# A change to a kernel

A Trainium2 kernel in raw Bass. Each change is traced through the code before it is run; then its result is given, and at the end why.

## The inputs

From the reference program:

~~~python
kernel_name = 'mk_gnn_preln_d2_gnn_r64_61bb0b'
~~~

The reference program's inputs, by name, type and shape:

~~~text
x: float32 [10000, 512]
src: int32 [15000]
dst: int32 [15000]
L0_gnn_W_l: float32 [3, 512, 512]
L0_gnn_W_r: float32 [3, 512, 512]
L0_gnn_b: float32 [3, 512]
L0_gnn_ln_g: float32 [3, 512]
L0_gnn_ln_b: float32 [3, 512]
L1_gnn_Ws_self: float32 [3, 512, 512]
L1_gnn_Ws_neigh: float32 [3, 512, 512]
L1_gnn_bs: float32 [3, 512]
~~~

## The kernel

This version passes the check below. Parts that the changes do not touch are left out, as marked.

~~~python
import concourse.bass as bass
from concourse import mybir
from contextlib import ExitStack
F32 = mybir.dt.float32
F32R = mybir.dt.float32r
BF16 = mybir.dt.bfloat16
I32 = mybir.dt.int32
ALU = mybir.AluOpType
ACT = mybir.ActivationFunctionType
AX = mybir.AxisListType
ds = bass.ds
P = 128
LN_EPS = 1e-5
def build_gnn(nc, x, src, dst, W_l, W_r, b0, ln_g, ln_b, Ws_self, Ws_neigh, b1, out):
    N, D = x.shape
    E = src.shape[0]
    KC = D // P
    LA, LB = W_l.shape[0], Ws_self.shape[0]
    L = LA + LB
    QUAD = 4
    NQ = -(-N // (QUAD * P))
    NT = NQ * QUAD
    NP = NT * P
    EP = max(p for p in range(1, P + 1) if E % p == 0)
    EC = E // EP
    CB = max(b for b in range(1, 7) if EC % (2 * b) == 0)
    LG = 8
    EK = -(-E // (P * LG)) * LG
    UNIT = 2 * P
    CH = 2 * (NT + E // UNIT + 1)
    FAR = 1 << 20
    node_tab = nc.dram_tensor("node_tab", (NP, 2), F32, kind="Internal").ap()
    comp_tab = nc.dram_tensor("comp_tab", (P * EK, 2), I32, kind="Internal").ap()
    edge_tab = nc.dram_tensor("edge_tab", (P * CH, 4), F32, kind="Internal").ap()
    H = [nc.dram_tensor(f"h{l}", (NP, D), F32, kind="Internal").ap() for l in range(L)]
    x1_dram = nc.dram_tensor("x1", (NP, D), F32, kind="Internal").ap()
    wp = [nc.dram_tensor(f"wp{l}", (P, 4, KC * D), F32, kind="Internal").ap() for l in range(L)]
    ctx = ExitStack()
    with ctx:
        def sb(name, shape, dt):
            return ctx.enter_context(nc.sbuf_tensor(name, shape, dt))
        def sem(name):
            return ctx.enter_context(nc.semaphore(name))
        banks = [ctx.enter_context(nc.psum_tensor(f"bank{i}", [P, 512], F32)) for i in range(8)]
# ... lines 45 to 58 left out
        eps = sb("eps", [P, 1], F32)
        bias = sb("bias", [P, L, D], F32)
# ... lines 61 to 63 left out
        G = sb("G", [P, QUAD, 2, D], F32)
# ... lines 65 to 68 left out
        OUT = sb("OUT", [P, QUAD, D], F32)
        wtmp, wcen = OUT[:, 0:2, :], OUT[:, 2:4, :]
        W = sb("W", [P, 4, KC, D], F32R)
# ... lines 72 to 85 left out
        Y = sb("Y", [P, QUAD, D], F32)
# ... lines 87 to 122 left out
        X = sb("X", [P, QUAD, KC, P], F32)
        XR = sb("XR", [P, QUAD, D], F32)
        xhi = sb("xhi", [P, 2, KC, P], F32R)
        xlo = sb("xlo", [P, 2, KC, P], F32R)
        vhi = sb("vhi", [P, KC, P], F32R)
        vlo = sb("vlo", [P, KC, P], F32R)
# ... lines 129 to 133 left out
        ymv = sb("ymv", [P, 2, 2], F32)
        ystat = sb("ystat", [P, 2, 4], F32)
        row_in = [X[:, :, :, :].rearrange("p q c k -> p q (c k)"), XR[:, :, :]]
        row_out = G[:, :, :, :].rearrange("p (b a) c d -> p b (a c) d", b=2)
        S = sb("S", [P, QUAD, 2, P], F32R)
        ghi = sb("ghi", [P, 2, D], F32R)
        glo = sb("glo", [P, 2, D], F32R)
        V = sb("V", [P, D], F32)
        XG = sb("XG", [P, 2, D], F32)
        XS = sb("XS", [P, 2, P], F32)
# ... lines 144 to 199 left out
        W_loaded = [sem(f"W_loaded{i}") for i in range(2)]
# ... lines 201 to 213 left out
        y_stats = sem("y_stats")
        y_std = sem("y_std")
# ... lines 216 to 221 left out
        xlo_ready = sem("xlo_ready")
        xr_ready = sem("xr_ready")
        h_ready = sem("h_ready")
        hb_ready = sem("hb_ready")
# ... lines 226 to 236 left out
        v_turned = sem("v_turned")
        vhi_ready = sem("vhi_ready")
        vlo_ready = sem("vlo_ready")
# ... lines 240 to 246 left out
        H_CREDIT = QUAD
        OUT_CREDIT = QUAD
        HB_CREDIT = 2
        S_CREDIT = QUAD
        G_CREDIT = QUAD
        psT = [banks[0], banks[1]]
        psH = [banks[2], banks[3]]
        psV, psVT = banks[4], banks[5]
        block = ctx.enter_context(nc.Block())
        def wait_alone(eng, name, value):
            eng.wait_ge(name, value)
            eng.sem_inc(waits_passed[eng.engine.name], 1)
        def within(value, low, high):
            return nc.s_assert_within(value, low, high,
                                      skip_runtime_bounds_check_because="the tables and loops keep it there")
        def heavy_quads(eng, qh, nh):
            with eng.Fori(0, nh) as h:
                yield within(qh + h, 0, NQ - 1), h
        def quad_before(q):
            return within(q - 1, 0, NQ - 2)
        def first_heavy(eng):
            return (eng.value_load(scal_i[0:1, 0:1], min_val=0, max_val=NQ - 1),
                    eng.value_load(scal_i[0:1, 5:6], min_val=1, max_val=NQ))
        @block.sync
        def _(sp):
            sp.dma_start(src_i[:, :], src.rearrange("(p c) -> p c", p=EP)).then_inc(edges_loaded, 16)
            sp.dma_start(dst_i[:, :], dst.rearrange("(p c) -> p c", p=EP)).then_inc(edges_loaded, 16)
            for l in range(LA):
                sp.dma_start(bias[:, l, :], b0[l, :].partition_broadcast(P)).then_inc(vecs_loaded, 16)
                sp.dma_start(gain[:, l, :], ln_g[l, :].partition_broadcast(P)).then_inc(vecs_loaded, 16)
                sp.dma_start(shift[:, l, :], ln_b[l, :].partition_broadcast(P)).then_inc(vecs_loaded, 16)
            for l in range(LB):
                sp.dma_start(bias[:, LA + l, :], b1[l, :].partition_broadcast(P)).then_inc(vecs_loaded, 16)
            sp.wait_ge(consts_made, 10)
            sp.dma_start(comp_tab.rearrange("(p c) t -> p (c t)", p=P), zeros[:, 0:2 * EK].bitcast(I32)).then_inc(comp_zeroed, 16)
# ... lines 282 to 303 left out
            def load_tile(l, q, j):
                n = (l * NQ + q) * QUAD + j
                wait_alone(sp, h_ready, n + 1)
                if l < LA:
                    if not (l == 0 and isinstance(q, int) and q == 0):
                        wait_alone(sp, xr_ready, n + 1 - QUAD)
                sp.dma_start(X[:, j, :, :], H[l][ds((QUAD * q + j) * P, P), :]
                             .rearrange("p (c k) -> p c k", c=KC)).then_inc(x_loaded[j], 16)
            def load_x1(q, j):
                wait_alone(sp, out_ready, ((L - 1) * NQ + q) * QUAD + j + 1)
                sp.dma_start(XR[:, j, :], x1_dram[ds((QUAD * q + j) * P, P), :]).then_inc(x1_loaded[j], 16)
            def store_tile(l, q, j):
                n = (l * NQ + q) * QUAD + j
                wait_alone(sp, out_ready, n + 1 + OUT_CREDIT)
                sp.dma_start(H[l + 1][ds((QUAD * q + j) * P, P), :], OUT[:, j, :]).then_inc(out_stored[j], 16)
            def store_x1(q, j):
                wait_alone(sp, x1_ready, QUAD * q + j + 1)
                sp.dma_start(x1_dram[ds((QUAD * q + j) * P, P), :], Y[:, j, :]).then_inc(x1_stored[j], 16)
            for l in range(L):
                if l:
                    sp.wait_ge(h_ready, l * NT + H_CREDIT)
                sp.dma_start(W[:, 0:2, :, :].bitcast(F32).rearrange("p m c n -> p m (c n)"), wp[l][:, 0:2, :]).then_inc(W_loaded[0], 16)
                sp.dma_start(W[:, 2:4, :, :].bitcast(F32).rearrange("p m c n -> p m (c n)"), wp[l][:, 2:4, :]).then_inc(W_loaded[1], 16)
                for j in range(QUAD):
                    if l:
# ... lines 329 to 351 left out
        def _(pool):
# ... lines 353 to 358 left out
            nc.gpsimd.memset(ones_row[:, :], 1.0).then_inc(consts_made, 1)
            nc.gpsimd.memset(eps[:, :], LN_EPS).then_inc(consts_made, 1)
            nc.gpsimd.memset(ctab[:, :, :], 0.0).then_inc(consts_made, 1)
            nc.gpsimd.memset(cnt_pb[:, :], 0.0).then_inc(consts_made, 1)
            pool.wait_ge(comp_placed, 1)
            pool.wait_ge(comp_zeroed, 16)
            def compact(g, b, free):
                if free is not None:
                    wait_alone(pool, comp_stored[b], 16 * CB * free)
                nc.gpsimd.tensor_copy(stage_ci[:, b, :], comp_i[:, ds(g * CB, CB)]).then_inc(comp_staged, 1)
                nc.gpsimd.tensor_copy(stage_ce[:, b, :, :], ends_i[:, ds(g * CB, CB), :]).then_inc(comp_staged, 1)
                wait_alone(pool, comp_staged, 2 * g + 2)
                for c in range(CB):
                    pool.indirect_dma_start(
                        out=comp_tab, out_offset=bass.IndirectOffsetOnAxis(ap=stage_ci[:, b, c:c + 1], axis=0),
                        in_=stage_ce[:, b, c, :], in_offset=None, bounds_check=P * EK - 1,
                        oob_is_err=False).then_inc(comp_stored[b], 16)
            for b in range(2):
                compact(b, b, None)
# ... lines 378 to 400 left out
            def gather_x(i, b, free):
                for j in range(QUAD):
                    t = QUAD * (2 * i + b) + j
                    if free:
                        wait_alone(pool, a_out, t + 1 - 2 * QUAD)
                    nc.gpsimd.tensor_copy(astage[:, QUAD * b + j:QUAD * b + j + 1], pos_read_i[:, ds(t, 1)]).then_inc(a_staged, 1)
                    wait_alone(pool, a_staged, t + 1)
                    pool.indirect_dma_start(
                        out=row_in[b][:, j, :], out_offset=None, in_=x,
                        in_offset=bass.IndirectOffsetOnAxis(ap=astage[:, QUAD * b + j:QUAD * b + j + 1], axis=0)
                        ).then_inc(a_loaded[QUAD * b + j], 16)
# ... lines 412 to 419 left out
            with pool.Fori(0, chunk_groups) as g:
# ... lines 421 to 424 left out
                for c in range(LG):
                    pool.indirect_dma_start(
                        out=edge_tab, out_offset=bass.IndirectOffsetOnAxis(ap=stage_pi[:, c:c + 1], axis=0),
                        in_=stage_pr[:, c, :], in_offset=None, bounds_check=P * CH - 1,
                        oob_is_err=False).then_inc(put_stored, 16)
                wait_alone(pool, put_stored, 16 * LG * (g + 1))
            pool.dma_start(edges_b[:, :, :].rearrange("p c t -> p (c t)"),
# ... lines 432 to 436 left out
            def gather_neighbours(l, q, h, j):
# ... lines 438 to 441 left out
                extra = pool.value_load(unit_i[0:1, 2, ds(t, 1)], min_val=0, max_val=CH // 2)
                wait_alone(pool, glo_ready, hn + 1)
                wait_alone(pool, g_summed, hn + 1)
                nc.gpsimd.tensor_copy(stage_i[:, j, :], edge_row[:, ds(2 * unit, 2)]).then_inc(g_staged, 1)
                nc.gpsimd.tensor_copy(stage_f[:, j, :].rearrange("p (a t) -> p a t", a=2),
                                      edge_dw[:, ds(2 * unit, 2), :]).then_inc(g_staged, 1)
                wait_alone(pool, g_staged, 2 * hn + 2)
                for c in range(2):
                    pool.indirect_dma_start(
                        out=G[:, j, c, :], out_offset=None, in_=H[l],
                        in_offset=bass.IndirectOffsetOnAxis(ap=stage_i[:, j, c:c + 1], axis=0)).then_inc(g_loaded[j], 16)
                for c in range(2):
                    last = nc.gpsimd.tensor_scalar(S[:, j, c, :], iota[:, 0:P], stage_f[:, j, 2 * c:2 * c + 1],
                                                   None, ALU.is_equal)
                last.then_inc(s_built, 1)
                with pool.If(more > 0):
                    with pool.Fori(0, more) as k:
# ... lines 459 to 473 left out
            def gather_x_again(q, j):
                n = QUAD * q + j
                wait_alone(pool, out_ready, (LA - 1) * NT + n + 1)
                with pool.If(q > 0):
                    wait_alone(pool, x1_stored[j], 16 * q)
                nc.gpsimd.tensor_copy(astage[:, j:j + 1], pos_read_i[:, ds(n, 1)]).then_inc(y_staged, 1)
                wait_alone(pool, y_staged, n + 1)
                pool.indirect_dma_start(
                    out=Y[:, j, :], out_offset=None, in_=x,
                    in_offset=bass.IndirectOffsetOnAxis(ap=astage[:, j:j + 1], axis=0)).then_inc(y_loaded[j], 16)
            pool.sem_inc(fin_staged, QUAD)
            def scatter_out(q, j):
                n = QUAD * q + j
                if not isinstance(q, int):
                    n = within(n, 0, NT - 1)
                wait_alone(pool, out_ready, (L - 1) * NT + n + 1 + OUT_CREDIT)
                nc.gpsimd.tensor_copy(astage[:, j:j + 1], pos_node_i[:, ds(n, 1)]).then_inc(fin_staged, 1)
                wait_alone(pool, fin_staged, n + 1 + QUAD)
                pool.indirect_dma_start(
                    out=out, out_offset=bass.IndirectOffsetOnAxis(ap=astage[:, j:j + 1], axis=0),
                    in_=OUT[:, j, :], in_offset=None, bounds_check=N - 1, oob_is_err=False).then_inc(fin_stored[j], 16)
            for l in range(L):
                for j in range(QUAD):
# ... lines 497 to 528 left out
        def _(pe):
# ... lines 530 to 532 left out
            mm(banks[7][0:EP, 0:1], below[0:EP, 0:EP], e_f[:, 5, EC - 1:EC], start=True, stop=True)
            mm(banks[7][:, 2:3], ones[0:EP, :], e_f[:, 5, EC - 1:EC], start=True, stop=True).then_inc(others_based, 1)
            cnt = banks[5][0:NT, 0:2 * P]
            mm(cnt, zeros[:, 0:NT], zeros[:, 0:2 * P], start=True, stop=False, skip_group_check=True)
            with pe.Fori(0, EC // (2 * CB)) as i:
                for b in range(2):
                    pe.wait_ge(cnt_built, 2 * i + b + 1)
                    for c in range(CB):
                        last = mm(cnt, oh_hi[:, b, c, :], oh_lo[:, b, c, :, :].rearrange("p a k -> p (a k)"),
                                  start=False, stop=False, skip_group_check=True)
                    last.then_inc(cnt_used, 1)
            mm(cnt, zeros[:, 0:NT], zeros[:, 0:2 * P], start=False, stop=True, skip_group_check=True).then_inc(cnt_done, 1)
            pe.wait_ge(heavy_counted, 1)
            mm(banks[6][0:NT, 0:1], below[0:NT, 0:NT], nd[:, 6, P - 1:P], start=True, stop=True)
            mm(banks[6][:, 2:3], ones[0:NT, :], nd[:, 6, P - 1:P], start=True, stop=True).then_inc(heavy_based, 1)
            pe.wait_ge(tab_built, 1)
            mm(banks[0][:, 0:NT], nd[:, 8, :], ident[0:NT, 0:NT], start=True, stop=True)
            mm(banks[0][:, P:P + NT], nd[:, 3, :], ident[0:NT, 0:NT], start=True, stop=True).then_inc(qa_turned, 1)
            perm = banks[1][:, 0:2 * NT]
            mm(perm, zeros[:, 0:P], zeros[:, 0:2 * NT], start=True, stop=False, skip_group_check=True)
            with pe.Fori(0, NQ // 2) as i:
                for b in range(2):
                    pe.wait_ge(perm_built, 2 * i + b + 1)
                    for c in range(QUAD):
                        last = mm(perm, perm_oh[:, b, c, 0:P], perm_oh[:, b, c, P:], start=False, stop=False,
                                  skip_group_check=True)
                    last.then_inc(perm_used, 1)
            mm(perm, zeros[:, 0:P], zeros[:, 0:2 * NT], start=False, stop=True, skip_group_check=True).then_inc(perm_done, 1)
            for l in range(L):
                for k in range(8):
                    m, c = k // KC, k % KC
                    if l < LA:
# ... lines 565 to 568 left out
                        for nb in range(KC):
                            last = nc.tensor.transpose(banks[6 + k % 2][:, nb * P:(nb + 1) * P],
                                                       wraw[:, 1 - m, nb, c * P:(c + 1) * P], ident[:, :])
                        last.then_inc(w_turned, 1)
            pe.wait_ge(buck_counted, 1)
            mm(banks[4][:, 0:NT], below[:, :], cnt_pb[:, :], start=True, stop=True)
            mm(banks[4][:, P:P + NT], ones[:, :], cnt_pb[:, :], start=True, stop=True).then_inc(buck_based, 1)
            pe.wait_ge(tables_ready, 1)
            qh, nh = first_heavy(pe)
            extra_all = pe.value_load(scal_i[0:1, 2:3], min_val=0, max_val=E // UNIT + 1)
            pe.sem_inc(h_ready, H_CREDIT)
            pe.sem_inc(g_summed, S_CREDIT)
            pe.sem_inc(xg_used, 1)
            def turn(l, q, j):
                n = (l * NQ + q) * QUAD + j
                pe.wait_ge(x_loaded[j], 16 * (l * NQ + q) + 16)
                pe.wait_ge(xlo_ready, n + 1)
                for c in range(KC):
                    last = nc.tensor.transpose(psT[j % 2][:, c * P:(c + 1) * P], X[:, j, c, :], ident[:, :])
                last.then_inc(xt_ready, 1)
            def sum_neighbours(l, q, h, j):
                t = QUAD * q + j
                hn = QUAD * (l * nh + h) + j
                more = pe.value_load(unit_i[0:1, 1, ds(t, 1)], min_val=0, max_val=E // UNIT)
                extra = pe.value_load(unit_i[0:1, 2, ds(t, 1)], min_val=0, max_val=CH // 2)
                pe.wait_ge(glo_ready, hn + 1 + G_CREDIT)
                pe.wait_ge(s_built, hn + 1)
                for c, part in ((0, ghi), (0, glo), (1, ghi)):
                    mm(psV[:, :], S[:, j, c, :], part[:, c, :], start=c == 0 and part is ghi, stop=False,
                       skip_group_check=True)
                with pe.If(more > 0):
                    with pe.Fori(0, more) as k:
                        e = l * extra_all + extra + k
                        pe.wait_ge(xg_loaded, 32 * e + 32)
                        pe.wait_ge(xs_built, e + 1)
                        for c in range(2):
                            last = mm(psV[:, :], XS[:, c, :], XG[:, c, :], start=False, stop=False, skip_group_check=True)
                        last.then_inc(xg_used, 1)
                mm(psV[:, :], S[:, j, 1, :], glo[:, 1, :], start=False, stop=True,
                   skip_group_check=True).then_inc(g_summed, 1)
            def turn_v(l, h, j):
                pe.wait_ge(v_ready, QUAD * (l * nh + h) + j + 1)
                for c in range(KC):
                    last = nc.tensor.transpose(psVT[:, c * P:(c + 1) * P], V[:, c * P:(c + 1) * P], ident[:, :])
                last.then_inc(v_turned, 1)
            def products(h, hi, lo, w, first, final):
                last = None
                for c in range(KC):
                    mm(h, hi[:, c, :], W[:, w, c, :], start=first and c == 0, stop=False, skip_group_check=True)
                    mm(h, hi[:, c, :], W[:, w + 1, c, :], start=False, stop=False, skip_group_check=True)
                    last = mm(h, lo[:, c, :], W[:, w, c, :], start=False, stop=final and c == KC - 1,
                              skip_group_check=True)
                return last
            def tile(l, q, j, h=None):
                n = (l * NQ + q) * QUAD + j
                if j < QUAD - 1:
                    turn(l, q, j + 1)
                else:
                    with pe.If(q < NQ - 1):
                        turn(l, within(q + 1, 1, NQ - 1), 0)
                pe.wait_ge(xlo_ready, n + 1 + 2)
                pe.wait_ge(hb_ready, n + 1)
                last = products(psH[j % 2][:, :], xhi[:, j % 2], xlo[:, j % 2], 0, True, h is None)
                if h is not None:
                    if j < QUAD - 1:
                        sum_neighbours(l, q, h, j + 1)
                    else:
                        with pe.If(q < NQ - 1):
                            sum_neighbours(l, within(q + 1, 1, NQ - 1), h + 1, 0)
                    pe.wait_ge(W_loaded[1], 16 * (l + 1))
                    pe.wait_ge(vlo_ready, QUAD * (l * nh + h) + j + 1)
                    last = products(psH[j % 2][:, :], vhi, vlo, 2, False, True)
                last.then_inc(h_ready, 1)
                if h is not None:
                    if j < QUAD - 1:
                        turn_v(l, h, j + 1)
                    else:
                        with pe.If(q < NQ - 1):
                            turn_v(l, h + 1, 0)
            for l in range(L):
                turn(l, 0, 0)
                pe.wait_ge(W_loaded[0], 16 * (l + 1))
                with pe.If(qh > 0):
                    with pe.Fori(0, qh) as q:
                        for j in range(QUAD):
                            tile(l, q, j)
                sum_neighbours(l, qh, 0, 0)
                turn_v(l, 0, 0)
                for q, h in heavy_quads(pe, qh, nh):
                    for j in range(QUAD):
                        tile(l, q, j, h)
        @block.scalar
        def _(act):
            for l in range(L):
                for k in range(8):
                    m, c = k // KC, k % KC
                    i = 8 * l + k
                    if l < LA:
                        act.wait_ge(w_turned, i + 1)
                        if i >= 2:
                            act.wait_ge(w_low, i - 1)
                        nc.scalar.activation(wtmp[:, k % 2, :], banks[6 + k % 2][:, :], ACT.Copy,
                                             accum_out=wsum[:, k % 2:k % 2 + 1]).then_inc(w_copied, 1)
                        act.wait_ge(w_centred, i + 1)
                        if l and k == 0:
                            act.wait_ge(wp_stored, 16 * l)
                        nc.scalar.copy(W[:, 2 * m, c, :], wcen[:, k % 2, :]).then_inc(w_high, 1)
                    else:
                        if k == 0:
                            act.wait_ge(w_summed, l + 1)
                            act.wait_ge(wp_stored, 16 * l)
                        nc.scalar.copy(W[:, 2 * m, c, :], wraw[:, 1 - m, c, :]).then_inc(w_high, 1)
            def normalise(i, b, free):
                s = 2 * i + b
                act.wait_ge(a_stats, s + 1)
                nc.scalar.activation(ms[:, b, 0, :], mv[:, b, :, 1], ACT.Sqrt, bias=eps[:, 0:1]).then_inc(a_std, 1)
                act.wait_ge(a_norm, s + 1)
                for j in range(QUAD):
                    if free:
                        act.wait_ge(a_stored[QUAD * b + j], 16 * i)
                    nc.scalar.activation(row_out[:, b, j, :], row_in[b][:, j, :], ACT.Relu, bias=ms[:, b, 2, j:j + 1],
                                         scale=ms[:, b, 1, j:j + 1]).then_inc(a_out, 1)
            for b in range(2):
                normalise(0, b, False)
            with act.Fori(1, NQ // 2) as i:
                for b in range(2):
                    normalise(i, b, True)
            act.wait_ge(tables_ready, 1)
            qh, nh = first_heavy(act)
            act.sem_inc(out_ready, OUT_CREDIT)
            for j in range(QUAD):
                act.sem_inc(out_stored[j], 16)
            def split(l, q, j):
                n = (l * NQ + q) * QUAD + j
                act.wait_ge(xt_ready, n + 1)
                act.wait_ge(h_ready, n + 1 + H_CREDIT - 2)
                nc.scalar.copy(xhi[:, j % 2, :, :].rearrange("p c k -> p (c k)"), psT[j % 2][:, :]).then_inc(xhi_ready, 1)
                if l < LA:
                    act.wait_ge(out_ready, n + 1)
                    nc.scalar.copy(XR[:, j, :], X[:, j, :, :].rearrange("p c k -> p (c k)")).then_inc(xr_ready, 1)
            def weigh(l, q, h, j):
                hq = l * nh + h
                act.wait_ge(g_loaded[j], 32 * hq + 32)
                act.wait_ge(s_built, QUAD * hq + j + 1)
                act.wait_ge(g_summed, QUAD * hq + j + S_CREDIT)
                for c in range(2):
                    nc.scalar.activation(ghi[:, c, :], G[:, j, c, :], ACT.Copy,
                                         scale=stage_f[:, j, 2 * c + 1:2 * c + 2]).then_inc(ghi_ready, 1)
            def normalise_x1(q, j, m):
                act.wait_ge(y_norm, m + 1 + 2)
                act.wait_ge(out_stored[j], 16 * ((LA - 1) * NQ + q) + 16)
                nc.scalar.activation(OUT[:, j, :], Y[:, j, :], ACT.Relu, bias=ystat[:, j % 2, 2:3],
                                     scale=ystat[:, j % 2, 1:2]).then_inc(out_ready, 1)
            def back(l, q, j, n):
                act.wait_ge(hb_ready, n + 1 + HB_CREDIT)
                if l < LA:
                    nc.scalar.activation(SQ, HB[:, j % 2, :], ACT.Square,
                                         accum_out=stat[:, j % 2, 0:1]).then_inc(sq_ready, 1)
                    act.wait_ge(sq_ready, n + 1)
                    nc.scalar.activation(stat[:, j % 2, 1:2], stat[:, j % 2, 0:1], ACT.Sqrt,
                                         bias=eps[:, 0:1], scale=1.0 / D).then_inc(std_ready, 1)
                    if l == LA - 1:
                        m = n - (LA - 1) * NT
                        act.wait_ge(y_stats, m + 1)
                        nc.scalar.activation(ystat[:, j % 2, 0:1], ymv[:, j % 2, 1:2], ACT.Sqrt,
                                             bias=eps[:, 0:1]).then_inc(y_std, 1)
                elif l < L - 1:
                    act.wait_ge(out_stored[j], 16 * (l * NQ + q) + 16)
                    nc.scalar.activation(OUT[:, j, :], HB[:, j % 2, :], ACT.Relu).then_inc(out_ready, 1)
            def tile(l, q, j, h=None):
                if h is not None:
                    act.wait_ge(v_turned, QUAD * (l * nh + h) + j + 1)
                    nc.scalar.copy(vhi[:, :, :].rearrange("p c k -> p (c k)"), psVT[:, :]).then_inc(vhi_ready, 1)
                if j < QUAD - 1:
                    split(l, q, j + 1)
                else:
                    with act.If(q < NQ - 1):
                        split(l, within(q + 1, 1, NQ - 1), 0)
                        if h is not None:
                            weigh(l, within(q + 1, 1, NQ - 1), h + 1, 0)
                if h is not None and j < QUAD - 1:
                    weigh(l, q, h, j + 1)
                if l == LA - 1:
                    if j >= 2:
                        normalise_x1(q, j - 2, QUAD * q + j - 2)
                    else:
                        with act.If(q > 0):
                            normalise_x1(quad_before(q), QUAD + j - 2, QUAD * q + j - 2)
                if l < L - 1:
                    if j:
                        back(l, q, j - 1, (l * NQ + q) * QUAD + j - 1)
                    else:
                        with act.If(q > 0):
                            back(l, quad_before(q), QUAD - 1, (l * NQ + q) * QUAD - 1)
            for l in range(L):
                split(l, 0, 0)
                with act.If(qh > 0):
                    with act.Fori(0, qh) as q:
                        for j in range(QUAD):
                            tile(l, q, j)
                weigh(l, qh, 0, 0)
                for q, h in heavy_quads(act, qh, nh):
                    for j in range(QUAD):
                        tile(l, q, j, h)
                if l == LA - 1:
                    normalise_x1(NQ - 1, QUAD - 2, NT - 2)
                if l < L - 1:
                    back(l, NQ - 1, QUAD - 1, (l + 1) * NT - 1)
                if l == LA - 1:
                    normalise_x1(NQ - 1, QUAD - 1, NT - 1)
        @block.vector
        def _(dve):
            v = nc.vector
            chain = [0]
            def link(ins):
                chain[0] += 1
                ins.then_inc(dve_chain, 1)
                dve.wait_ge(dve_chain, chain[0])
            def bc_in(ap, n):
                return ap.unsqueeze(2).broadcast_to([ap.shape[0], ap.shape[1], n])
            def bc_out(ap, n):
                return ap.unsqueeze(1).broadcast_to([ap.shape[0], n, ap.shape[1]])
            dve.wait_ge(consts_made, 10)
            v.tensor_copy(iota[:, :], iota_i[:, :])
            v.tensor_copy(slot[:, :], slot_i[:, :])
# ... lines 794 to 828 left out
            def count_step(i, b, static):
                if not static:
                    dve.wait_ge(cnt_used, i - 1)
                cols = ds(i * CB, CB)
                v.tensor_tensor(oh_hi[:, b, :, :], bc_out(iota_b[0:EP, 0:NT], CB), bc_in(dhi_b[:, cols], NT), ALU.is_equal)
                v.tensor_tensor(oh_lo[:, b, :, 0, :], bc_out(iota_b[0:EP, :], CB), bc_in(dlo_b[:, cols], P),
                                ALU.is_equal).then_inc(cnt_link, 1)
                dve.wait_ge(cnt_link, i + 1)
                v.tensor_tensor(oh_lo[:, b, :, 1, :], oh_lo[:, b, :, 0, :], bc_in(self_b[:, cols], P),
                                ALU.mult).then_inc(cnt_built, 1)
# ... lines 839 to 915 left out
            for l in range(L):
# ... lines 917 to 920 left out
                for k in range(8):
# ... lines 922 to 932 left out
                    v.tensor_tensor(W[:, 2 * m + 1, c, :], full, W[:, 2 * m, c, :].bitcast(F32),
                                    ALU.subtract).then_inc(w_low, 1)
            def stats(i, b, free):
                s = 2 * i + b
# ... lines 937 to 942 left out
                for j in range(QUAD):
                    last = v.bn_aggr(mv[:, b, j, :], mvb[:, b, j, :])
                last.then_inc(a_stats, 1)
                dve.wait_ge(a_std, s + 1)
                v.reciprocal(ms[:, b, 1, :], ms[:, b, 0, :]).then_inc(a_link, 1)
# ... lines 948 to 968 left out
            def in_buckets(k):
                b = within(k + qh0, 0, NQ - 1)
                v.tensor_tensor(bk_eq[:, :, :], bc_in(iota[:, ds(QUAD * b, QUAD)], EK), bc_out(c_bk, QUAD),
                                ALU.is_equal).then_inc(buck_link, 1)
                return ds(QUAD * b, QUAD), ds(QUAD * b, 1)
# ... lines 974 to 998 left out
            def in_buckets_again(k):
                b = within(k + qh0, 0, NQ - 1)
                v.tensor_tensor(bk_eq[:, :, :], bc_in(iota[:, ds(QUAD * b, QUAD)], EK), bc_out(c_bk, QUAD),
                                ALU.is_equal).then_inc(buck2_link, 1)
                return ds(QUAD * b, QUAD), ds(QUAD * b, 1)
# ... lines 1004 to 1032 left out
            link(v.tensor_scalar(unit_i[0:1, 1, :], units[0:1, :], -1.0, 0.0, ALU.add, ALU.max))
            link(v.tensor_tensor(tot[0:1, :], ucum[0:1, :], iota[0:1, 0:NT], ALU.subtract))
            link(v.tensor_scalar(tot[0:1, :], tot[0:1, :], nsm[0:1, 9:10], 0.0, ALU.add, ALU.max))
            link(v.tensor_copy(unit_i[0:1, 2, :], tot[0:1, :]))
            link(v.tensor_tensor(nsm[0:1, 10:11], tot[0:1, NT - 1:NT], units[0:1, NT - 1:NT], ALU.add))
            link(v.tensor_scalar(nsm[0:1, 10:11], nsm[0:1, 10:11], -1.0, None, ALU.add))
            v.tensor_copy(scal_i[0:1, 2:3], nsm[0:1, 10:11]).then_inc(tables_ready, 1)
            dve.wait_ge(tables_ready, 1)
            qh, nh = first_heavy(dve)
            dve.sem_inc(xlo_ready, 2)
            dve.sem_inc(hb_ready, HB_CREDIT)
            dve.sem_inc(y_link, 3)
            dve.sem_inc(y_norm, 2)
            dve.sem_inc(glo_ready, G_CREDIT)
            dve.sem_inc(ln_chain, 3)
            def split(l, q, j):
                n = (l * NQ + q) * QUAD + j
                dve.wait_ge(xhi_ready, n + 1)
                v.tensor_tensor(xlo[:, j % 2, :, :].rearrange("p c k -> p (c k)"), psT[j % 2][:, :],
                                xhi[:, j % 2, :, :].bitcast(F32).rearrange("p c k -> p (c k)"),
                                ALU.subtract).then_inc(xlo_ready, 1)
            def back(l, q, j, n):
                dve.wait_ge(std_ready, n + 1)
                v.reciprocal(stat[:, j % 2, 2:3], stat[:, j % 2, 1:2]).then_inc(ln_chain, 1)
                dve.wait_ge(ln_chain, 3 * n + 4)
                v.scalar_tensor_tensor(T1, HB[:, j % 2, :], stat[:, j % 2, 2:3], gain[:, l, :],
                                       ALU.mult, ALU.mult).then_inc(ln_chain, 1)
                dve.wait_ge(ln_chain, 3 * n + 5)
                v.tensor_tensor(T2, T1, shift[:, l, :], ALU.add).then_inc(ln_chain, 1)
                dve.wait_ge(ln_chain, 3 * n + 6)
                dve.wait_ge(xr_ready, n + 1)
                if l < LA - 1:
                    dve.wait_ge(out_stored[j], 16 * (l * NQ + q) + 16)
                    v.scalar_tensor_tensor(OUT[:, j, :], T2, 0.0, XR[:, j, :], ALU.max, ALU.add).then_inc(out_ready, 1)
                    return
                m = n - (LA - 1) * NT
                v.scalar_tensor_tensor(T1, T2, 0.0, XR[:, j, :], ALU.max, ALU.add).then_inc(y_link, 1)
                dve.wait_ge(y_link, 3 * m + 4)
                wait_alone(dve, y_loaded[j], 16 * q + 16)
                v.tensor_tensor(Y[:, j, :], Y[:, j, :], T1, ALU.add).then_inc(x1_ready, 1)
                dve.wait_ge(x1_ready, m + 1)
                v.bn_stats(ymvb[:, :], Y[:, j, :]).then_inc(y_link, 1)
                wait_alone(dve, y_link, 3 * m + 5)
                v.bn_aggr(ymv[:, j % 2, :], ymvb[:, :]).then_inc(y_stats, 1)
            def weigh(l, h, j):
                for c in range(2):
                    dve.wait_ge(ghi_ready, 2 * (QUAD * (l * nh + h) + j) + c + 1)
                    last = v.scalar_tensor_tensor(glo[:, c, :], G[:, j, c, :], stage_f[:, j, 2 * c + 1:2 * c + 2],
                                                  ghi[:, c, :].bitcast(F32), ALU.mult, ALU.subtract)
                last.then_inc(glo_ready, 1)
            def complete(l, q, h, j):
                dve.wait_ge(g_summed, QUAD * (l * nh + h) + j + 1 + S_CREDIT)
                dve.wait_ge(x_loaded[j], 16 * (l * NQ + q) + 16)
                v.scalar_tensor_tensor(V[:, :], X[:, j, :, :].rearrange("p c k -> p (c k)"), own[:, ds(QUAD * q + j, 1)],
                                       psV[:, :], ALU.mult, ALU.add).then_inc(v_ready, 1)
            def x1_scale(j, m):
                dve.wait_ge(y_std, m + 1)
                v.reciprocal(ystat[:, j % 2, 1:2], ystat[:, j % 2, 0:1]).then_inc(y_link, 1)
                dve.wait_ge(y_link, 3 * m + 6)
                v.scalar_tensor_tensor(ystat[:, j % 2, 2:3], ymv[:, j % 2, 0:1], -1.0, ystat[:, j % 2, 1:2],
                                       ALU.mult, ALU.mult).then_inc(y_norm, 1)
            def tile(l, q, j, h=None):
                n = (l * NQ + q) * QUAD + j
                if h is not None:
                    hn = QUAD * (l * nh + h) + j
                    dve.wait_ge(vhi_ready, hn + 1)
                    v.tensor_tensor(vlo[:, :, :].rearrange("p c k -> p (c k)"), psVT[:, :],
                                    vhi[:, :, :].bitcast(F32).rearrange("p c k -> p (c k)"),
                                    ALU.subtract).then_inc(vlo_ready, 1)
                if j < QUAD - 1:
                    split(l, q, j + 1)
                else:
                    with dve.If(q < NQ - 1):
                        split(l, within(q + 1, 1, NQ - 1), 0)
                        if h is not None:
                            weigh(l, h + 1, 0)
                if h is not None and j < QUAD - 1:
                    weigh(l, h, j + 1)
                if l < LA:
                    if j:
                        back(l, q, j - 1, (l * NQ + q) * QUAD + j - 1)
                    else:
                        with dve.If(q > 0):
                            back(l, quad_before(q), QUAD - 1, (l * NQ + q) * QUAD - 1)
                if h is not None:
                    if j < QUAD - 1:
                        complete(l, q, h, j + 1)
                    else:
                        with dve.If(q < NQ - 1):
                            complete(l, within(q + 1, 1, NQ - 1), h + 1, 0)
                dve.wait_ge(h_ready, n + 1 + H_CREDIT)
                if LA <= l < L - 1:
                    if l > LA or j >= 2:
                        dve.wait_ge(out_ready, n + 1 + OUT_CREDIT - 2)
                    else:
                        dve.wait_ge(out_ready, n + 1 + OUT_CREDIT - 2)
                v.tensor_tensor(HB[:, j % 2, :], psH[j % 2][:, :], bias[:, l, :], ALU.add).then_inc(hb_ready, 1)
                if l == LA - 1:
                    if j:
                        x1_scale(j - 1, QUAD * q + j - 1)
                    else:
                        with dve.If(q > 0):
                            x1_scale(QUAD - 1, QUAD * q - 1)
                if l == L - 1:
                    dve.wait_ge(hb_ready, n + 1 + HB_CREDIT)
                    wait_alone(dve, x1_loaded[j], 16 * q + 16)
                    with dve.If(q > 0):
                        wait_alone(dve, fin_stored[j], 16 * q)
                    v.tensor_tensor(OUT[:, j, :], HB[:, j % 2, :], XR[:, j, :], ALU.add).then_inc(out_ready, 1)
            for l in range(L):
# ... lines 1143 to 1145 left out
                split(l, 0, 0)
                with dve.If(qh > 0):
                    with dve.Fori(0, qh) as q:
                        for j in range(QUAD):
                            tile(l, q, j)
                weigh(l, 0, 0)
                complete(l, qh, 0, 0)
                for q, h in heavy_quads(dve, qh, nh):
# ... lines 1154 to 1159 left out
_INS = ["x", "src", "dst", "L0_gnn_W_l", "L0_gnn_W_r", "L0_gnn_b", "L0_gnn_ln_g", "L0_gnn_ln_b",
        "L1_gnn_Ws_self", "L1_gnn_Ws_neigh", "L1_gnn_bs"]
def kernel(**inputs):
# ... lines 1163 to 1168 left out
    for name in _INS:
        a = _np.ascontiguousarray(inputs[name])
        arrays[f"in_{name}"] = a
        args.append(nc.dram_tensor(f"in_{name}", a.shape, _mybir.dt.from_np(a.dtype), kind="ExternalInput").ap())
    shape = inputs["x"].shape
    args.append(nc.dram_tensor("out_0", shape, _mybir.dt.float32, kind="ExternalOutput").ap())
# ... lines 1175 to 1178 left out
~~~

## The check

Each version is built for the chip and then run in the instruction-level simulator with its race detector on. The run must end, and the outputs must be finite and agree with the reference within bounds. A version can fail by a data race, a semaphore race, a deadlock, NaN or inf, wrong values, a read of memory that it has not written, or a refusal by the build. The simulator fills memory that was never written with NaN and refuses most reads of bytes that still belong to an earlier tile.

## Change 1, to the kernel above

~~~diff
--- before.py
+++ after.py
@@ -611,15 +611,15 @@
                 for c in range(KC):
                     last = nc.tensor.transpose(psVT[:, c * P:(c + 1) * P], V[:, c * P:(c + 1) * P], ident[:, :])
                 last.then_inc(v_turned, 1)
-            def products(h, hi, lo, w, first, final):
+            def products(h, hi, lo, w, chunks, first, final):
                 last = None
-                for c in range(KC):
+                for c in chunks:
                     mm(h, hi[:, c, :], W[:, w, c, :], start=first and c == 0, stop=False, skip_group_check=True)
                     mm(h, hi[:, c, :], W[:, w + 1, c, :], start=False, stop=False, skip_group_check=True)
                     last = mm(h, lo[:, c, :], W[:, w, c, :], start=False, stop=final and c == KC - 1,
                               skip_group_check=True)
                 return last
-            def tile(l, q, j, h=None):
+            def tile(l, q, j):
                 n = (l * NQ + q) * QUAD + j
                 if j < QUAD - 1:
                     turn(l, q, j + 1)
@@ -628,23 +628,32 @@
                         turn(l, within(q + 1, 1, NQ - 1), 0)
                 pe.wait_ge(xlo_ready, n + 1 + 2)
                 pe.wait_ge(hb_ready, n + 1)
-                last = products(psH[j % 2][:, :], xhi[:, j % 2], xlo[:, j % 2], 0, True, h is None)
-                if h is not None:
-                    if j < QUAD - 1:
-                        sum_neighbours(l, q, h, j + 1)
-                    else:
-                        with pe.If(q < NQ - 1):
-                            sum_neighbours(l, within(q + 1, 1, NQ - 1), h + 1, 0)
-                    pe.wait_ge(W_loaded[1], 16 * (l + 1))
-                    pe.wait_ge(vlo_ready, QUAD * (l * nh + h) + j + 1)
-                    last = products(psH[j % 2][:, :], vhi, vlo, 2, False, True)
-                last.then_inc(h_ready, 1)
-                if h is not None:
-                    if j < QUAD - 1:
-                        turn_v(l, h, j + 1)
-                    else:
-                        with pe.If(q < NQ - 1):
-                            turn_v(l, h + 1, 0)
+                products(psH[j % 2][:, :], xhi[:, j % 2], xlo[:, j % 2], 0, range(KC), True, True).then_inc(h_ready, 1)
+            def heavy_tile(l, q, h, j):
+                n = (l * NQ + q) * QUAD + j
+                acc = psH[j % 2][:, :]
+                pe.wait_ge(xlo_ready, n + 1 + 2)
+                pe.wait_ge(hb_ready, n + 1)
+                products(acc, xhi[:, j % 2], xlo[:, j % 2], 0, range(KC), True, False)
+                if j < QUAD - 1:
+                    turn(l, q, j + 1)
+                else:
+                    with pe.If(q < NQ - 1):
+                        turn(l, within(q + 1, 1, NQ - 1), 0)
+                pe.wait_ge(W_loaded[1], 16 * (l + 1))
+                pe.wait_ge(vlo_ready, QUAD * (l * nh + h) + j + 1)
+                products(acc, vhi, vlo, 2, range(KC // 2), False, False)
+                if j < QUAD - 1:
+                    sum_neighbours(l, q, h, j + 1)
+                else:
+                    with pe.If(q < NQ - 1):
+                        sum_neighbours(l, within(q + 1, 1, NQ - 1), h + 1, 0)
+                products(acc, vhi, vlo, 2, range(KC // 2, KC), False, True).then_inc(h_ready, 1)
+                if j < QUAD - 1:
+                    turn_v(l, h, j + 1)
+                else:
+                    with pe.If(q < NQ - 1):
+                        turn_v(l, h + 1, 0)
             for l in range(L):
                 turn(l, 0, 0)
                 pe.wait_ge(W_loaded[0], 16 * (l + 1))
@@ -656,7 +665,7 @@
                 turn_v(l, 0, 0)
                 for q, h in heavy_quads(pe, qh, nh):
                     for j in range(QUAD):
-                        tile(l, q, j, h)
+                        heavy_tile(l, q, h, j)
         @block.scalar
         def _(act):
             for l in range(L):
@@ -735,31 +744,39 @@
                 elif l < L - 1:
                     act.wait_ge(out_stored[j], 16 * (l * NQ + q) + 16)
                     nc.scalar.activation(OUT[:, j, :], HB[:, j % 2, :], ACT.Relu).then_inc(out_ready, 1)
-            def tile(l, q, j, h=None):
-                if h is not None:
-                    act.wait_ge(v_turned, QUAD * (l * nh + h) + j + 1)
-                    nc.scalar.copy(vhi[:, :, :].rearrange("p c k -> p (c k)"), psVT[:, :]).then_inc(vhi_ready, 1)
+            def split_next(l, q, j):
                 if j < QUAD - 1:
                     split(l, q, j + 1)
                 else:
                     with act.If(q < NQ - 1):
                         split(l, within(q + 1, 1, NQ - 1), 0)
-                        if h is not None:
+            def back_before(l, q, j):
+                if l < L - 1:
+                    if j:
+                        back(l, q, j - 1, (l * NQ + q) * QUAD + j - 1)
+                    else:
+                        with act.If(q > 0):
+                            back(l, quad_before(q), QUAD - 1, (l * NQ + q) * QUAD - 1)
+            def tile(l, q, j, h=None):
+                if h is None:
+                    split_next(l, q, j)
+                else:
+                    act.wait_ge(v_turned, QUAD * (l * nh + h) + j + 1)
+                    nc.scalar.copy(vhi[:, :, :].rearrange("p c k -> p (c k)"), psVT[:, :]).then_inc(vhi_ready, 1)
+                    if j < QUAD - 1:
+                        weigh(l, q, h, j + 1)
+                    else:
+                        with act.If(q < NQ - 1):
                             weigh(l, within(q + 1, 1, NQ - 1), h + 1, 0)
-                if h is not None and j < QUAD - 1:
-                    weigh(l, q, h, j + 1)
                 if l == LA - 1:
                     if j >= 2:
                         normalise_x1(q, j - 2, QUAD * q + j - 2)
                     else:
                         with act.If(q > 0):
                             normalise_x1(quad_before(q), QUAD + j - 2, QUAD * q + j - 2)
-                if l < L - 1:
-                    if j:
-                        back(l, q, j - 1, (l * NQ + q) * QUAD + j - 1)
-                    else:
-                        with act.If(q > 0):
-                            back(l, quad_before(q), QUAD - 1, (l * NQ + q) * QUAD - 1)
+                back_before(l, q, j)
+                if h is not None:
+                    split_next(l, q, j)
             for l in range(L):
                 split(l, 0, 0)
                 with act.If(qh > 0):
@@ -1051,7 +1068,7 @@
                 v.tensor_tensor(xlo[:, j % 2, :, :].rearrange("p c k -> p (c k)"), psT[j % 2][:, :],
                                 xhi[:, j % 2, :, :].bitcast(F32).rearrange("p c k -> p (c k)"),
                                 ALU.subtract).then_inc(xlo_ready, 1)
-            def back(l, q, j, n):
+            def scale_shift(l, q, j, n):
                 dve.wait_ge(std_ready, n + 1)
                 v.reciprocal(stat[:, j % 2, 2:3], stat[:, j % 2, 1:2]).then_inc(ln_chain, 1)
                 dve.wait_ge(ln_chain, 3 * n + 4)
@@ -1059,6 +1076,7 @@
                                        ALU.mult, ALU.mult).then_inc(ln_chain, 1)
                 dve.wait_ge(ln_chain, 3 * n + 5)
                 v.tensor_tensor(T2, T1, shift[:, l, :], ALU.add).then_inc(ln_chain, 1)
+            def residual(l, q, j, n):
                 dve.wait_ge(ln_chain, 3 * n + 6)
                 dve.wait_ge(xr_ready, n + 1)
                 if l < LA - 1:
@@ -1085,35 +1103,46 @@
                 dve.wait_ge(x_loaded[j], 16 * (l * NQ + q) + 16)
                 v.scalar_tensor_tensor(V[:, :], X[:, j, :, :].rearrange("p c k -> p (c k)"), own[:, ds(QUAD * q + j, 1)],
                                        psV[:, :], ALU.mult, ALU.add).then_inc(v_ready, 1)
+            def back(l, q, j, n):
+                scale_shift(l, q, j, n)
+                residual(l, q, j, n)
             def x1_scale(j, m):
                 dve.wait_ge(y_std, m + 1)
                 v.reciprocal(ystat[:, j % 2, 1:2], ystat[:, j % 2, 0:1]).then_inc(y_link, 1)
                 dve.wait_ge(y_link, 3 * m + 6)
                 v.scalar_tensor_tensor(ystat[:, j % 2, 2:3], ymv[:, j % 2, 0:1], -1.0, ystat[:, j % 2, 1:2],
                                        ALU.mult, ALU.mult).then_inc(y_norm, 1)
-            def tile(l, q, j, h=None):
-                n = (l * NQ + q) * QUAD + j
-                if h is not None:
-                    hn = QUAD * (l * nh + h) + j
-                    dve.wait_ge(vhi_ready, hn + 1)
-                    v.tensor_tensor(vlo[:, :, :].rearrange("p c k -> p (c k)"), psVT[:, :],
-                                    vhi[:, :, :].bitcast(F32).rearrange("p c k -> p (c k)"),
-                                    ALU.subtract).then_inc(vlo_ready, 1)
+            def split_next(l, q, j):
                 if j < QUAD - 1:
                     split(l, q, j + 1)
                 else:
                     with dve.If(q < NQ - 1):
                         split(l, within(q + 1, 1, NQ - 1), 0)
-                        if h is not None:
-                            weigh(l, h + 1, 0)
-                if h is not None and j < QUAD - 1:
-                    weigh(l, h, j + 1)
+            def before(l, q, j, do):
                 if l < LA:
                     if j:
-                        back(l, q, j - 1, (l * NQ + q) * QUAD + j - 1)
+                        do(l, q, j - 1, (l * NQ + q) * QUAD + j - 1)
                     else:
                         with dve.If(q > 0):
-                            back(l, quad_before(q), QUAD - 1, (l * NQ + q) * QUAD - 1)
+                            do(l, quad_before(q), QUAD - 1, (l * NQ + q) * QUAD - 1)
+            def tile(l, q, j, h=None):
+                n = (l * NQ + q) * QUAD + j
+                if h is None:
+                    split_next(l, q, j)
+                    before(l, q, j, back)
+                else:
+                    dve.wait_ge(vhi_ready, QUAD * (l * nh + h) + j + 1)
+                    v.tensor_tensor(vlo[:, :, :].rearrange("p c k -> p (c k)"), psVT[:, :],
+                                    vhi[:, :, :].bitcast(F32).rearrange("p c k -> p (c k)"),
+                                    ALU.subtract).then_inc(vlo_ready, 1)
+                    if j < QUAD - 1:
+                        weigh(l, h, j + 1)
+                    else:
+                        with dve.If(q < NQ - 1):
+                            weigh(l, h + 1, 0)
+                    before(l, q, j, scale_shift)
+                    split_next(l, q, j)
+                    before(l, q, j, residual)
                 if h is not None:
                     if j < QUAD - 1:
                         complete(l, q, h, j + 1)
~~~

### Trace

1. Hunks in order.
- PE `products` gains `chunks`; it touches psH banks 2 and 3, `W`, and the hi/lo operands.
- PE `tile` loses its heavy branch and keeps turn, products and `h_ready`.
- PE `heavy_tile` is new: x products, `turn(j+1)`, wait `W_loaded[1]` and `vlo_ready`, half the v products, `sum_neighbours(j+1)`, second half, `h_ready`, `turn_v(j+1)`. Banks: psH 2/3, psT 0/1, psV 4, psVT 5.
- PE layer loop calls `heavy_tile(l, q, h, j)`.
- ACT `split_next` and `back_before` are cut out. The heavy order becomes vhi, weigh, `normalise_x1`, back, split. It was vhi, split, weigh, `normalise_x1`, back.
- DVE `back` is cut into `scale_shift` (through `T2`) and `residual` (from the wait on `ln_chain` 3n+6, including `y_stats`).
- DVE `split_next` and `before` are new. The heavy order becomes vlo, weigh, scale_shift, split, residual, complete.

2. `products` with two ranges. KC is 4, since `range(8)` with `m, c = k // KC, k % KC` covers m = 0, 1. The x call runs c = 0..3 with `start` at c = 0 only and `stop` never. The v call over `range(0, 2)` has first False and final False. The call over `range(2, 4)` sets `stop` on the lo matmul at c = 3 and carries `h_ready`. Between the halves `sum_neighbours` starts a group in bank 4 and `turn(j+1)` writes banks 0/1. Are the bits of bank 2 or 3 cleared by those starts? The Trainium skill says that a first matmul clears bits only in its own bank and the quadrants it writes, so psH keeps its partial sum. Light tiles pass `range(KC), True, True`, which gives the old sequence with `stop` at c = 3.

3. psV reuse. `sum_neighbours(j+1)` starts with a wait on `glo_ready` at hn+1+`G_CREDIT`, that is, weigh(j+1) done on DVE. DVE issues weigh(j+1) after the vlo of tile j, which waits on `vhi_ready`, hence on `v_turned`, hence on the `v_ready` that `complete(j)` raises. So the read of psV for tile j has ended before the start. This is closed by `dve.wait_ge(vhi_ready, QUAD * (l * nh + h) + j + 1)`.

4. psVT and vhi/vlo. `turn_v(j+1)` writes bank 5 after the wait on `vlo_ready` for j, and the ACT copy precedes that through `vhi_ready`. The ACT write of vhi for j+1 waits on `v_turned`, raised by a PE instruction issued after all v matmuls of j; the skill has matmuls start and complete in program order. No overlap there.

5. `turn(j+1)` after the x products. It waits on `xlo_ready` at n+2 with a credit of 2, so n real splits, through tile n-1, the last reader of psT[(j+1)%2]. The x products of j need n+1 real splits, raised by `split(j)` in the previous tile body. Can the x products wait on something that needs `turn(j+1)`? `split(j)` needs only `turn(j)`, issued one tile earlier or before the loop. No cycle on the PE side.

6. ACT and DVE in a layer before LA-1, if there is one. ACT `back(j-1)` waits on `hb_ready` (raised in DVE tile j-1), runs Square and Sqrt, and ends. Then `split(j+1)` waits on `xt_ready`, `h_ready` at n+4 (n real, tile j-1 done) and `out_ready` at n+2 (n-2 real; DVE has finished residual of j-2, so n-1). DVE scale_shift needs `std_ready`, which ACT raises before its split. DVE split then gets `xhi_ready`. This order moves on, and the `xr_ready` wait for j-1 was met by an earlier split.

7. The same in layer LA-1, where the ACT back has one more wait. The lines are
`if l == LA - 1:` / `m = n - (LA - 1) * NT` / `act.wait_ge(y_stats, m + 1)`.
The printed increment of `y_stats` is `v.bn_aggr(ymv[:, j % 2, :], ymvb[:, :]).then_inc(y_stats, 1)`, at the end of the DVE `residual`. The question is whether DVE can reach it before it needs something that ACT issues after this wait.

Take the first heavy quad, j = 1, with tile 0 having local index m0 (QUAD*q).
- ACT: vhi(1), `weigh(2)`, `normalise_x1` for m0-1 if q > 0, then `back_before` calls back for tile 0. Square and Sqrt raise `std_ready`. Then it waits on `y_stats` ≥ m0+1. `split_next`, which would run `split(2)`, comes after.
- DVE: vlo(1), `weigh(2)`, `before(l, q, j, scale_shift)` for tile 0 (its `std_ready` arrives), then `split_next` runs `split(2)`, whose first line is `dve.wait_ge(xhi_ready, n + 1)` for tile 2. Only after it comes `before(l, q, j, residual)` for tile 0.

`xhi_ready` for tile 2 is raised only by the ACT `split(2)`, behind the wait on `y_stats` for tile 0. `y_stats` for tile 0 is raised by DVE behind the wait on `xhi_ready` for tile 2. Each stands in front of the other's increment.

8. Does a credit break the ring? The printed credits are `xlo_ready`, `hb_ready`, `y_link`, `y_norm`, `glo_ready`, `ln_chain`, `h_ready`, `g_summed`, `xg_used`, `out_ready`, `out_stored` and `fin_staged`. None is for `y_stats` or `xhi_ready`. The waits m+1 and n+1 use no offset, whereas credited ones add one, so one increment per tile is the count in use. In the old code ACT ran split(j+1) before back, and DVE ran split before the whole back, which met these waits in order.

9. Is the place always reached? `first_heavy` loads nh with `min_val=1`, so each layer has a heavy quad with j = 1. Layer LA-1 satisfies `l < L - 1`, as L = LA + LB with LB at least 1. If q > 0 in the first heavy quad, the ring appears already at j = 0: ACT `back_before` takes QUAD-1 of the quad before, under `act.If(q > 0)`, ahead of split(1), and DVE puts split(1) ahead of that tile's residual.

10. Remaining places. `T2` stays live across the DVE split. The split writes only `xlo`, and where `T1` and `T2` lie is left out. `XR[:, j+1]` is rewritten by the ACT split only after `out_ready` shows tile n-3 consumed. `ghi` is rewritten after `g_summed`, and `glo` after `ghi_ready`. Pool's order in the main loop is left out, but its waits bear only on gathers and cannot raise `xhi_ready` or `y_stats`.

11. Weighing: no race or bad value turned up in the earlier layers or in the split PSUM group. The ring in layer LA-1 holds on every schedule, since both engines issue in order and both waits are unconditional. The forecast is a run that stops with ACT on `y_stats` and DVE on `xhi_ready`, after which PE and the queues starve.

Verdict before the run: it deadlocks (chance of passing: 3 in 100).

### Result

The version deadlocked.

~~~text
DeadlockException: Deadlock detected!
simulate(): machine quiescent with 15 timeline(s) still parked — deadlock:
  Core 0: DVE waits for ACT, ACT waits for DVE.
  The program has branches, so an instruction said to be still to come may never run.
  Core 0: DVE is stuck at I-13629 (TensorTensor, kernel.py:1068): xhi_ready (Sem203) is 209 and must be >= 210. ACT I-10736 (TensorCopy, kernel.py:714) would add 1, but comes 4 instructions after I-10723, where ACT is stuck; 30 more instructions would add to it.
  Core 0: ACT is stuck at I-10723 (Activation, kernel.py:742): y_stats (Sem187) is 47 and must be >= 48. DVE I-13665 (BNStatsAggregate, kernel.py:1094) would add 1, but comes 13 instructions after I-13629, where DVE is stuck; 4 more instructions would add to it.
  Core 0: PE is stuck at I-7328 (Matmult, kernel.p
~~~

## Trying a fix

Step 7 found this ring, in step 9's j = 0 form. DVE I-13629 needs `xhi_ready` 210 (is 209) from ACT's `split`; ACT I-10723 needs `y_stats` 48 (is 47) from DVE's `residual`. Only ACT's `y_stats` wait and `y_std` Sqrt must follow that split.

~~~diff
--- before.py
+++ after.py
@@ -729,5 +729,5 @@
                 nc.scalar.activation(OUT[:, j, :], Y[:, j, :], ACT.Relu, bias=ystat[:, j % 2, 2:3],
                                      scale=ystat[:, j % 2, 1:2]).then_inc(out_ready, 1)
-            def back(l, q, j, n):
+            def back_start(l, q, j, n):
                 act.wait_ge(hb_ready, n + 1 + HB_CREDIT)
                 if l < LA:
@@ -737,12 +737,16 @@
                     nc.scalar.activation(stat[:, j % 2, 1:2], stat[:, j % 2, 0:1], ACT.Sqrt,
                                          bias=eps[:, 0:1], scale=1.0 / D).then_inc(std_ready, 1)
-                    if l == LA - 1:
-                        m = n - (LA - 1) * NT
-                        act.wait_ge(y_stats, m + 1)
-                        nc.scalar.activation(ystat[:, j % 2, 0:1], ymv[:, j % 2, 1:2], ACT.Sqrt,
-                                             bias=eps[:, 0:1]).then_inc(y_std, 1)
                 elif l < L - 1:
                     act.wait_ge(out_stored[j], 16 * (l * NQ + q) + 16)
                     nc.scalar.activation(OUT[:, j, :], HB[:, j % 2, :], ACT.Relu).then_inc(out_ready, 1)
+            def x1_std(l, q, j, n):
+                m = n - (LA - 1) * NT
+                act.wait_ge(y_stats, m + 1)
+                nc.scalar.activation(ystat[:, j % 2, 0:1], ymv[:, j % 2, 1:2], ACT.Sqrt,
+                                     bias=eps[:, 0:1]).then_inc(y_std, 1)
+            def back(l, q, j, n):
+                back_start(l, q, j, n)
+                if l == LA - 1:
+                    x1_std(l, q, j, n)
             def split_next(l, q, j):
                 if j < QUAD - 1:
@@ -751,11 +755,11 @@
                     with act.If(q < NQ - 1):
                         split(l, within(q + 1, 1, NQ - 1), 0)
-            def back_before(l, q, j):
+            def back_before(l, q, j, do):
                 if l < L - 1:
                     if j:
-                        back(l, q, j - 1, (l * NQ + q) * QUAD + j - 1)
+                        do(l, q, j - 1, (l * NQ + q) * QUAD + j - 1)
                     else:
                         with act.If(q > 0):
-                            back(l, quad_before(q), QUAD - 1, (l * NQ + q) * QUAD - 1)
+                            do(l, quad_before(q), QUAD - 1, (l * NQ + q) * QUAD - 1)
             def tile(l, q, j, h=None):
                 if h is None:
@@ -775,7 +779,9 @@
                         with act.If(q > 0):
                             normalise_x1(quad_before(q), QUAD + j - 2, QUAD * q + j - 2)
-                back_before(l, q, j)
+                back_before(l, q, j, back if h is None else back_start)
                 if h is not None:
                     split_next(l, q, j)
+                    if l == LA - 1:
+                        back_before(l, q, j, x1_std)
             for l in range(L):
                 split(l, 0, 0)
~~~

ACT now raises `std_ready`, then runs the split that DVE awaits, and only then waits on `y_stats`. DVE reaches `residual` with `xhi_ready` met, and needs `y_std` only in `x1_scale` at the end of its tile. Counts per tile stay the same, and light tiles and the layer's end keep the whole `back`. The remaining risk is a second fault hidden behind the ring, above all in the left-out orders of Pool and SP; it weighs little. Chance of passing: 84 in 100.

The patched version passed the check.

The run confirms that the cycle is gone and that the check finds no further fault; the patched version was not run on a chip. The patch cures the fault and keeps the change's order of back before split, giving up only the place of the `y_std` Sqrt. "must follow that split" is too strong: in DVE's `tile`, running `residual` before `split_next` in layer LA-1 would also break the cycle, which no run tested.

## Why change 1 failed

The rule is that two engines which issue in order may not each place a wait in front of the increment that the other one awaits. It follows from the order of waits and increments in each engine's code.

In the original kernel both engines ran the split before `back`, which protected these lines. A chip (not run) would hang too: the Trainium skill's page "Debugging Trainium Hangs" lists unsatisfiable semaphore waits as a cause.

The trace in hindsight. The forecast was right. Steps 7 and 8 decided it, and step 9 foresaw the actual place: j = 0 with q > 0, here q = 12.

Step 2, "Between the halves": in `heavy_tile`, `turn(l, q, j + 1)` stands after the x products and before the first half of the v products, and only `sum_neighbours` stands between the two halves. Its conclusion about the banks still holds.

Step 5, "needs only `turn(j)`": ACT's `split` also waits on `h_ready` and, for l < LA, on `out_ready`, as step 6 lists.

Step 8, "credited ones add one": `act.wait_ge(out_ready, n + 1)` and `wait_alone(sp, h_ready, n + 1)` add no offset although both semaphores have credits. The absence of a credit on `y_stats` and `xhi_ready` still holds.

Step 10, "bear only on gathers": Pool's `scatter_out` also waits, on `out_ready` and `fin_staged`, before a scatter. In the printed lines Pool still raises neither `xhi_ready` nor `y_stats`.

Step 11, "both waits are unconditional": at the j = 0 body that stopped, the `y_stats` wait is under `act.If(q > 0)`.

To carry over. When a helper is split or moved on two engines that signal each other, write each engine's waits and increments for one loop body in issue order, and check that the two never both stand at a wait whose missing increment the other raises only after its own wait. One such wait alone makes no ring between the two.
